# A change to a kernel

A Trainium2 kernel in Tile for eight cores. Each change is traced through the code before it is run; then its result is given, and at the end why.

## The inputs

From the reference program:

~~~python
kernel_name = 'mk_hybrid_d1_jaxref_r4_d764dd'
~~~

The reference program's inputs, by name, type and shape, before any split over the cores:

~~~text
L0_attn_a_x: bfloat16 [2, 2048, 256]
L0_attn_a_W_qkv: bfloat16 [256, 768]
L0_attn_a_b_qkv: bfloat16 [768]
L0_attn_a_ln_w: bfloat16 [256]
L0_attn_a_ln_b: bfloat16 [256]
L0_attn_b_W_q: bfloat16 [256, 256]
L0_attn_b_b_q: bfloat16 [256]
L0_attn_b_W_k: bfloat16 [256, 256]
L0_attn_b_b_k: bfloat16 [256]
L0_attn_b_W_v: bfloat16 [256, 256]
L0_attn_b_b_v: bfloat16 [256]
L0_attn_b_W_o: bfloat16 [256, 256]
L0_attn_b_b_o: bfloat16 [256]
L0_ffn_Wg: bfloat16 [256, 8]
L0_ffn_bg: bfloat16 [8]
L0_ffn_W1: bfloat16 [8, 256, 512]
L0_ffn_b1: bfloat16 [8, 512]
L0_ffn_W2: bfloat16 [8, 512, 256]
L0_ffn_b2: bfloat16 [8, 256]
~~~

## The kernel

This version passes the check below. Lines that stand in the diff are not repeated here, as marked.

~~~python
import ml_dtypes
import numpy as np
import concourse.bass as bass
import concourse.tile as tile
from concourse import mybir
BF = mybir.dt.bfloat16
F32 = mybir.dt.float32
U32 = mybir.dt.uint32
ALU = mybir.AluOpType
ACTF = mybir.ActivationFunctionType
AX = mybir.AxisListType
T = 2048
D = 256
C = 256
E = 8
H = 512
def input_shard_spec():
    return {}
def _tables():
    a = np.arange(128)[:, None]
    b = np.arange(128)[None, :]
    band = ((b >= a - 64) & (b <= a - 1)).astype(np.float32) / 128.0
    tri = np.zeros((128, 128), np.float32)
    tri[:64, :64] = (b >= a)[:64, :64] / 128.0
    ident = np.eye(128, dtype=np.float32)
    blk = (a // 16 == b // 16).astype(np.float32)
    blk17 = np.repeat((a // 16 == np.arange(8)[None, :]).astype(np.float32), 17, axis=1)
# ... lines 28 to 54 stand in the diff
        nc.scalar.preload_act_table_set("gelu_and_others")
# ... lines 56 to 74 stand in the diff
        bva = cp.tile([128, D], BF, name="bva")
        bvb = cp.tile([128, D], BF, name="bvb")
        bob = cp.tile([128, D], BF, name="bob")
        bgb = cp.tile([128, E], BF, name="bgb")
# ... lines 79 to 117 stand in the diff
        blk = shared[:, 384:512]
        blk17 = shared[:, 512:648]
        ones = cp.tile([1, 128], BF, name="ones")
        nc.vector.memset(ones[:], 1.0)
        warm = cp.tile([128, 256], BF, name="warm")
        nc.vector.memset(warm[:], 0.0)
        sBs = [cp.tile([64, 128], BF, name=f"sB{i}") for i in range(2)]
        for sb in sBs:
            nc.gpsimd.memset(sb[:], 0.0)
        mhalf = cp.tile([128, 2], F32, name="mhalf")
        nc.vector.memset(mhalf[:], -0.5)
        bvd = cp.tile([128, 2, D], F32, name="bvd")
        def warm_up(n):
# ... lines 131 to 141 stand in the diff
                pt = ps_m.tile([128, 2, D], BF, name="pt_w", tag="m")
                for k in range(2):
                    for o in range(2):
                        nc.tensor.transpose(
                            pt[:, k, 128 * o : 128 * o + 128], wraw[:, i, o, 128 * k : 128 * k + 128], ident
                        )
                nc.vector.tensor_copy(wT[:, i], pt[:])
                yield
        def evac(eng, dst, src):
            if eng == "act":
                nc.scalar.copy(dst, src)
            else:
                nc.vector.tensor_copy(dst, src)
        def ln_stats(srcs, tag):
            n = len(srcs)
            mv = wp.tile([128, n, 2], F32, name="mv", tag="mv" + tag)
            rs = wp.tile([128, n], F32, name="rs", tag="rs" + tag)
            bs = wp.tile([128, n, 6], F32, name="bs", tag="bs" + tag)
            for i, s in enumerate(srcs):
                nc.vector.bn_stats(bs[:, i], s)
            for i in range(n):
                nc.vector.bn_aggr(mv[:, i], bs[:, i])
            nc.vector.tensor_scalar_add(rs[:], mv[:, :, 1], 1e-5)
            nc.gpsimd.tensor_tensor(rs[:], rs[:], mhalf[:, 0:n], ALU.pow)
            return mv, rs
        def normalize(dst, src, mv, rs, i):
            nc.vector.tensor_scalar(dst, src, mv[:, i, 0:1], rs[:, i : i + 1], ALU.subtract, ALU.mult)
# ... lines 169 to 180 stand in the diff
            xns = []
            for n in range(2):
# ... lines 183 to 200 stand in the diff
                pq = ps_m.tile([128, C], F32, name="pq", tag="m")
                for k in range(2):
                    nc.tensor.matmul(
# ... lines 204 to 213 stand in the diff
                        pk[:], wqkv[:, k, 256 + 128 * j : 384 + 128 * j], xnT[:, k, b, :],
# ... lines 215 to 223 stand in the diff
                m = 128 if n < 2 else 64
                pv = ps_m.tile([128, D], F32, name="pv", tag="m")
                for k in range(2):
                    nc.tensor.matmul(
                        pv[0:m], xnT[:, k, b, 128 * n : 128 * n + m], wqkv[:, k, 512:768],
                        start=(k == 0), stop=(k == 1),
# ... lines 230 to 235 stand in the diff
                for k in range(2):
                    nc.tensor.matmul(
                        sc[:, 0:128], kT[:, k, 128 * n : 128 * n + 128], qT[:, k, 128 * n : 128 * n + 128],
                        start=(k == 0), stop=(k == 1),
                    )
                for k in range(2):
                    nc.tensor.matmul(
# ... lines 243 to 262 stand in the diff
                self.xT = wp.tile([128, 2, C], BF, name="xT")
                self.G = wp.tile([128, 2, 8], F32, name="G")
# ... lines 265 to 271 stand in the diff
                        nc.tensor.matmul(
                            pl[:, n], xT[:, k, 128 * n : 128 * n + 128], wg[:, k], start=(k == 0), stop=(k == 1)
                        )
                lg = wp.tile([128, 2, 8], F32, name="lg")
                nc.vector.tensor_tensor(lg[:], pl[:], bgb[:].unsqueeze(1).broadcast_to([128, 2, 8]), ALU.add)
                top = wp.tile([128, 2, 8], F32, name="top")
                idx = wp.tile([128, 2, 8], U32, name="idx")
                d = wp.tile([128, 2, 8], F32, name="d")
                for n in range(2):
                    nc.vector.max(top[:, n], lg[:, n])
                nc.vector.tensor_tensor(d[:], top[:], top[:, :, 0:1].broadcast_to([128, 2, 8]), ALU.subtract)
                th = wp.tile([128, 2, 8], F32, name="th")
                nc.scalar.activation(th[:], d[:], ACTF.Tanh, scale=0.1)
                for n in range(2):
# ... lines 286 to 291 stand in the diff
                nc.vector.tensor_scalar(ex[:], ex[:], 2.0, -1.0, ALU.mult, ALU.add)
                z = wp.tile([128, 2], F32, name="z")
                nc.vector.reduce_sum(z[:], ex[:], axis=AX.X)
                den = wp.tile([128, 2], F32, name="den")
                nc.vector.scalar_tensor_tensor(den[:], z[:], 1e-9, ex[:, :, 1], ALU.mult, ALU.add)
                nc.vector.tensor_scalar_add(den[:], den[:], 1.0)
# ... lines 298 to 326 stand in the diff
                for jp in range(2):
                    ph = ps_h.tile([128, 2, C], F32, name="ph", tag="ph")
                    for j in range(2):
                        hb = 2 * jp + j
                        for k in range(2):
                            nc.tensor.matmul(
                                ph[:, j], w1[:, e, k, 128 * hb : 128 * hb + 128], self.xT[:, k],
                                start=(k == 0), stop=(k == 1),
                            )
                    for j in range(2):
                        hb = 2 * jp + j
# ... lines 338 to 367 stand in the diff
            for g in range(2):
                nc.gpsimd.tensor_copy(vv[:, :, g, 128:129], dec[:, 0:2].unsqueeze(2))
            kf = wp.tile([128, 2, D], BF, name="kf")
            for n in range(2):
                pkv = ps_m.tile([128, 2, D], F32, name="pkv", tag="m")
                for k in range(2):
                    nc.tensor.matmul(
                        pkv[:, 0], xT[:, k, 128 * n : 128 * n + 128], wT[:, 1, k, :], start=(k == 0), stop=False
                    )
                nc.tensor.matmul(pkv[:, 0], ones[:], bkr[:], start=False, stop=True)
                for k in range(2):
# ... lines 379 to 385 stand in the diff
                )
            yield
            pkk = ps_m.tile([128, 2, 129], F32, name="pkk", tag="m")
            for g in range(2):
                for n in range(2):
                    nc.tensor.matmul(
                        pkk[:, g], kf[:, n, 128 * g : 128 * g + 128], vv[:, n, g], start=(n == 0), stop=(n == 1)
                    )
            tm = wp.tile([128, 2, 128], F32, name="tm")
            nc.vector.tensor_tensor(
                tm[:], pkk[:, :, 0:128], blk.unsqueeze(1).broadcast_to([128, 2, 128]), ALU.mult
            )
            nc.vector.tensor_copy(comp[b][:, :, 16:17], pkk[:, :, 128:129])
            nc.vector.reduce_sum(
# ... lines 400 to 405 stand in the diff
                for k in range(2):
# ... lines 407 to 415 stand in the diff
                kv[:].rearrange("p g e -> p (g e)"), kvall[b][:].rearrange("p r f -> p f r"), axis=AX.X
            )
            kvb = wp.tile([128, 2, 136], BF, name="kvb")
            nc.vector.tensor_tensor(
                kvb[:].rearrange("p g (h e) -> p g h e", e=17),
# ... lines 421 to 426 stand in the diff
                for g in range(2):
                    nc.tensor.matmul(
# ... lines 429 to 449 stand in the diff
                for g in range(2):
                    nc.tensor.matmul(
                        po[:], oT[:, g, 128 * n : 128 * n + 128], wT[:, 3, g, :], start=(g == 0), stop=(g == 1)
# ... lines 453 to 516 stand in the diff
~~~

## The check

Each version is built for the chip and then run in the instruction-level simulator with its race detector on. The run must end, and the outputs must be finite and agree with the reference within bounds. A version can fail by a data race, a semaphore race, a deadlock, NaN or inf, wrong values, a read of memory that it has not written, or a refusal by the build. The simulator fills memory that was never written with NaN and refuses most reads of bytes that still belong to an earlier tile. Tile gives a tile its slot at its first write; tiles of one tag take their slots in the order in which the code first writes them, while other ready work may be reordered; a deadlock over slots is found when the kernel is built.

## Change 1, to the kernel above

~~~diff
--- before.py
+++ after.py
@@ -28,27 +28,26 @@
     shared = np.concatenate([ident, band, tri, blk, blk17], axis=1).astype(ml_dtypes.bfloat16)
     first = band.copy()
     first[:64] = 0.0
-    mask0 = np.stack([first] + [band] * 7).astype(ml_dtypes.bfloat16)
+    mask0 = np.stack([first] + [band] * 7)
     n = np.arange(8)[:, None] * C + np.arange(C)[None, :]
     dec = np.exp(-n.astype(np.float64) / T)
     decp = np.ascontiguousarray(dec.reshape(8, 2, 128).transpose(0, 2, 1)).astype(np.float32)
     decp = np.concatenate([decp, (1e-6 / decp.astype(np.float64)).astype(np.float32)], axis=2)
-    iota = np.tile(np.arange(8, dtype=np.float32)[None, :], (128, 1))
-    return shared, mask0, decp, iota
+    iota = np.tile(np.arange(8, dtype=np.float32)[None, None, :], (8, 128, 1))
+    mine = np.concatenate([decp, iota, mask0.astype(np.float32)], axis=2)
+    return shared, np.ascontiguousarray(mine)
 def kernel(tc, ins, outs):
     nc = tc.nc
     x = ins["L0_attn_a_x"]
     out = outs[0]
-    shared_np, mask0_np, decp_np, iota_np = _tables()
+    shared_np, mine_np = _tables()
     shared_d = nc.inline_tensor(shared_np, name="c_shared")
-    mask0_d = nc.inline_tensor(mask0_np, name="c_mask0")
-    decp_d = nc.inline_tensor(decp_np, name="c_dec")
-    iota_d = nc.inline_tensor(iota_np, name="c_iota")
+    mine_d = nc.inline_tensor(mine_np, name="c_mine")
     from contextlib import ExitStack
     with ExitStack() as st:
         cp = st.enter_context(tc.sbuf_pool(name="const", bufs=1))
         wp = st.enter_context(tc.sbuf_pool(name="work", bufs=2))
-        hp = st.enter_context(tc.sbuf_pool(name="hid", bufs=3))
+        hp = st.enter_context(tc.sbuf_pool(name="hid", bufs=9))
         ps_h = st.enter_context(tc.psum_pool(name="psh", bufs=2))
         ps_o = st.enter_context(tc.psum_pool(name="pso", bufs=2))
         ps_m = st.enter_context(tc.psum_pool(name="psm", bufs=4))
@@ -56,19 +55,19 @@
         pid = nc.sync.partition_id()
         row0 = pid * C
         haloff = ((pid + 7) % 8) * C + 192
-        xs = cp.tile([128, 2, 2, D], BF, name="xs")
+        xs = [cp.tile([128, 2, D], BF, name=f"xs{b}") for b in range(2)]
         halo = cp.tile([128, D], BF, name="halo")
         wqkv = cp.tile([128, 2, 768], BF, name="wqkv")
         shared = cp.tile([128, 648], BF, name="shared")
-        mask0 = cp.tile([128, 128], BF, name="mask0")
-        brow = cp.tile([48, 128], BF, name="brow")
-        dec = cp.tile([128, 4], F32, name="dec")
+        mine = cp.tile([128, 140], F32, name="mine")
+        dec, iota, mask0 = mine[:, 0:4], mine[:, 4:12], mine[:, 12:140]
+        browa = cp.tile([6, 128], BF, name="browa")
+        brow = cp.tile([34, 128], BF, name="brow")
         wg = cp.tile([128, 2, E], BF, name="wg")
         w1 = cp.tile([128, E, 2, H], BF, name="w1")
         w2 = cp.tile([128, E, 4, D], BF, name="w2")
         b2 = cp.tile([8, D], BF, name="b2")
         wraw = cp.tile([128, 4, 2, D], BF, name="wraw")
-        iota = cp.tile([128, 8], F32, name="iota")
         bkr = cp.tile([1, D], BF, name="bkr")
         lnw = cp.tile([128, D], BF, name="lnw")
         lnb = cp.tile([128, D], BF, name="lnb")
@@ -79,39 +78,37 @@
         def bcast(name, n, lo=0):
             return ins[name][:].unsqueeze(0)[:, lo : lo + n].broadcast_to([128, n])
         nc.scalar.dma_start(out=shared[:], in_=shared_d[:, :])
+        nc.scalar.dma_start(out=browa[0:6, :], in_=ins["L0_attn_a_b_qkv"].rearrange("(j p) -> j p", p=128))
         nc.scalar.dma_start(out=wqkv[:], in_=ins["L0_attn_a_W_qkv"].rearrange("(k p) n -> p k n", p=128))
-        nc.scalar.dma_start(out=brow[32:38, :], in_=ins["L0_attn_a_b_qkv"].rearrange("(j p) -> j p", p=128))
         nc.scalar.dma_start(out=brow[0:32, :], in_=ins["L0_ffn_b1"].rearrange("e (j p) -> (e j) p", p=128))
-        nc.scalar.dma_start(out=brow[38:40, :], in_=ins["L0_attn_b_b_q"].rearrange("(j p) -> j p", p=128))
-        nc.scalar.dma_start(out=bva[:], in_=bcast("L0_attn_a_b_qkv", D, 512))
-        nc.scalar.dma_start(out=lnw[:], in_=bcast("L0_attn_a_ln_w", D))
-        nc.scalar.dma_start(out=lnb[:], in_=bcast("L0_attn_a_ln_b", D))
+        nc.scalar.dma_start(out=brow[32:34, :], in_=ins["L0_attn_b_b_q"].rearrange("(j p) -> j p", p=128))
+        nc.gpsimd.dma_start(out=bva[:], in_=bcast("L0_attn_a_b_qkv", D, 512))
+        nc.gpsimd.dma_start(out=lnb[:], in_=bcast("L0_attn_a_ln_b", D))
+        nc.gpsimd.dma_start(out=lnw[:], in_=bcast("L0_attn_a_ln_w", D))
         for b in range(2):
             nc.sync.dma_start(
-                out=xs[:, b], in_=x[b, bass.ds(row0, C), :].rearrange("(n p) d -> p n d", p=128)
+                out=xs[b][:], in_=x[b, bass.ds(row0, C), :].rearrange("(n p) d -> p n d", p=128)
             )
             nc.sync.dma_start(out=halo[64 * b : 64 * b + 64, :], in_=x[b, bass.ds(haloff, 64), :])
-        nc.sync.dma_start(out=mask0[:], in_=mask0_d[bass.ds(pid, 1), :, :].rearrange("o p f -> p (o f)"))
-        nc.sync.dma_start(out=dec[:], in_=decp_d[bass.ds(pid, 1), :, :].rearrange("o p f -> p (o f)"))
+        nc.sync.dma_start(out=mine[:], in_=mine_d[bass.ds(pid, 1), :, :].rearrange("o p f -> p (o f)"))
         nc.sync.dma_start(out=wg[:], in_=ins["L0_ffn_Wg"].rearrange("(k p) e -> p k e", p=128))
+        nc.sync.dma_start(out=bgb[:], in_=bcast("L0_ffn_bg", E))
         for e in range(0, E, 2):
             nc.sync.dma_start(
                 out=w1[:, e : e + 2], in_=ins["L0_ffn_W1"][e : e + 2].rearrange("e (k p) h -> p e k h", p=128)
             )
             if e == 0:
-                nc.sync.dma_start(out=bgb[:], in_=bcast("L0_ffn_bg", E))
-                nc.sync.dma_start(out=iota[:], in_=iota_d[:, :])
                 nc.sync.dma_start(out=b2[:], in_=ins["L0_ffn_b2"][:, :])
             nc.sync.dma_start(
                 out=w2[:, e : e + 2], in_=ins["L0_ffn_W2"][e : e + 2].rearrange("e (k p) d -> p e k d", p=128)
             )
+        nc.sync.dma_start(out=bvb[:], in_=bcast("L0_attn_b_b_v", D))
+        nc.sync.dma_start(out=bob[:], in_=bcast("L0_attn_b_b_o", D))
+        nc.sync.dma_start(out=bkr[:], in_=ins["L0_attn_b_b_k"][:].unsqueeze(0))
         for i, nm in enumerate("qkvo"):
             nc.sync.dma_start(
                 out=wraw[:, i], in_=ins["L0_attn_b_W_" + nm].rearrange("(o p) c -> p o c", p=128)
             )
-        nc.sync.dma_start(out=bkr[:], in_=ins["L0_attn_b_b_k"][:].unsqueeze(0))
-        nc.sync.dma_start(out=bvb[:], in_=bcast("L0_attn_b_b_v", D))
-        nc.sync.dma_start(out=bob[:], in_=bcast("L0_attn_b_b_o", D))
         ident = shared[:, 0:128]
         band = shared[:, 128:256]
         tri = shared[0:64, 256:320]
@@ -131,11 +128,12 @@
             pw = ps_h.tile([128, 256], F32, name="pwarm", tag="ph")
             for i in range(n):
                 nc.tensor.matmul(pw[:], warm[:, 0:128], warm[:], start=True, stop=True)
-        bcol = cp.tile([128, 40], F32, name="bcol")
-        def bias_cols():
-            pt = ps_m.tile([128, 40], BF, name="pt_b", tag="m")
-            nc.tensor.transpose(pt[:], brow[0:40, :], ident[0:40, 0:40])
-            nc.vector.tensor_copy(bcol[:], pt[:])
+        bqk = cp.tile([128, 6], F32, name="bqk")
+        bcol = cp.tile([128, 34], F32, name="bcol")
+        def bias_cols(dst, src, n):
+            pt = ps_m.tile([128, n], BF, name="pt_b", tag="m")
+            nc.tensor.transpose(pt[:], src[:], ident[0:n, 0:n])
+            nc.vector.tensor_copy(dst[:], pt[:])
         wT = cp.tile([128, 4, 2, D], BF, name="wT")
         def weight_T():
             for i in range(4):
@@ -169,12 +167,15 @@
         xnT = cp.tile([128, 2, 2, 320], BF, name="xnT")
         def halo_ln():
             mv, rs = ln_stats([halo[:]], "h")
+            yield
             hn = wp.tile([128, D], BF, name="hn")
             normalize(hn[:], halo[:], mv, rs, 0)
+            yield
             pt = ps_m.tile([128, 2, 128], BF, name="pt_h", tag="m")
             for k in range(2):
                 nc.tensor.transpose(pt[:, k], hn[:, 128 * k : 128 * k + 128], ident)
             nc.scalar.copy(xnT[:, :, :, 0:64], pt[:].rearrange("p k (b t) -> p k b t", b=2))
+            yield
         def ln_T(srcs, dst, tag, eng):
             mv, rs = ln_stats(srcs, tag)
             yield
@@ -183,18 +184,23 @@
                 xn = wp.tile([128, D], BF, name="xn", tag=f"xn{n}{tag}")
                 normalize(xn[:], srcs[n], mv, rs, n)
                 xns.append(xn)
+            yield
             pt = ps_m.tile([128, 2, 2, 128], BF, name="pt_x", tag="m")
             for n in range(2):
                 for k in range(2):
                     nc.tensor.transpose(pt[:, k, n], xns[n][:, 128 * k : 128 * k + 128], ident)
-            evac(eng, dst, pt[:].rearrange("p k n t -> p k (n t)"))
+            ptr = pt[:].rearrange("p k n t -> p k (n t)")
+            if eng == "both":
+                nc.vector.tensor_copy(dst[:, 0], ptr[:, 0])
+                nc.scalar.copy(dst[:, 1], ptr[:, 1])
+            else:
+                evac(eng, dst, ptr)
             yield
         x1 = [cp.tile([128, 2, D], F32, name=f"x1_{b}") for b in range(2)]
         def attn_a(b, eng):
-            yield from ln_T([xs[:, b, n] for n in range(2)], xnT[:, :, b, 64:320], "a", eng)
-            xlb = wp.tile([128, 2, D], F32, name="xlb")
-            for n in range(2):
-                nc.gpsimd.tensor_tensor(xlb[:, n], xs[:, b, n], lnb[:], ALU.add)
+            yield from ln_T(
+                [xs[b][:, n] for n in range(2)], xnT[:, :, b, 64:320], "a", "both" if b == 0 else "act"
+            )
             qT = wp.tile([128, 2, C], BF, name="qT")
             kT = wp.tile([128, 2, 320], BF, name="kT")
             for j in range(2):
@@ -204,10 +210,7 @@
                         pq[:], wqkv[:, k, 128 * j : 128 * j + 128], xnT[:, k, b, 64:320],
                         start=(k == 0), stop=(k == 1),
                     )
-                if eng == "act":
-                    nc.scalar.activation(qT[:, j], pq[:], ACTF.Identity, bias=bcol[:, 32 + j : 33 + j])
-                else:
-                    nc.vector.tensor_scalar_add(qT[:, j], pq[:], bcol[:, 32 + j : 33 + j])
+                nc.scalar.activation(qT[:, j], pq[:], ACTF.Identity, bias=bqk[:, j : j + 1])
                 pk = ps_m.tile([128, 320], F32, name="pk", tag="m")
                 for k in range(2):
                     nc.tensor.matmul(
@@ -215,9 +218,9 @@
                         start=(k == 0), stop=(k == 1),
                     )
                 if eng == "act":
-                    nc.scalar.activation(kT[:, j], pk[:], ACTF.Identity, bias=bcol[:, 34 + j : 35 + j])
+                    nc.scalar.activation(kT[:, j], pk[:], ACTF.Identity, bias=bqk[:, 2 + j : 3 + j])
                 else:
-                    nc.vector.tensor_scalar_add(kT[:, j], pk[:], bcol[:, 34 + j : 35 + j])
+                    nc.vector.tensor_scalar_add(kT[:, j], pk[:], bqk[:, 2 + j : 3 + j])
             yield
             v = wp.tile([128, 3, D], BF, name="v")
             for n in range(3):
@@ -230,6 +233,9 @@
                     )
                 nc.vector.tensor_tensor(v[0:m, n], pv[0:m], bva[0:m], ALU.add)
             yield
+            xlb = wp.tile([128, 2, D], F32, name="xlb")
+            for n in range(2):
+                nc.gpsimd.tensor_tensor(xlb[:, n], xs[b][:, n], lnb[:], ALU.add)
             sAs = []
             for n in range(2):
                 sc = ps_m.tile([128, 192], F32, name="sc", tag="m")
@@ -243,20 +249,31 @@
                         sc[0:64, 128:192], kT[:, k, 128 * n + 128 : 128 * n + 192],
                         qT[:, k, 128 * n + 64 : 128 * n + 128], start=(k == 0), stop=(k == 1),
                     )
-                sA = wp.tile([128, 128], BF, name="sA")
+                sA = wp.tile([128, 128], BF, name="sA", tag=f"sA{n}")
                 sAs.append(sA)
-                nc.vector.tensor_tensor(sA[:], sc[:, 0:128], mask0[:] if n == 0 else band, ALU.mult)
+                nc.vector.tensor_tensor(sA[:], sc[:, 0:128], mask0 if n == 0 else band, ALU.mult)
                 nc.vector.tensor_tensor(sBs[n][:, 64:128], sc[0:64, 128:192], tri, ALU.mult)
             yield
+            pos, sts = [], []
             for n in range(2):
                 po = ps_m.tile([128, D], F32, name="po", tag="m")
                 nc.tensor.matmul(po[:], sAs[n][:], v[:, n], start=True, stop=False)
                 nc.tensor.matmul(po[:], sBs[n][:], v[0:64, n + 1], start=False, stop=True)
-                mv, rs = ln_stats([po[:]], f"o{n}")
-                t = wp.tile([128, D], F32, name="t_o")
-                nc.vector.scalar_tensor_tensor(t[:], po[:], mv[:, 0, 0:1], lnw[:], ALU.subtract, ALU.mult)
-                nc.vector.scalar_tensor_tensor(x1[b][:, n], t[:], rs[:, 0:1], xlb[:, n], ALU.mult, ALU.add)
-                yield
+                pos.append(po)
+            yield
+            for n in range(2):
+                sts.append(ln_stats([pos[n][:]], f"o{n}"))
+            ts = []
+            for n in range(2):
+                t = wp.tile([128, D], F32, name="t_o", tag=f"t_o{n}")
+                nc.vector.scalar_tensor_tensor(t[:], pos[n][:], sts[n][0][:, 0, 0:1], lnw[:], ALU.subtract, ALU.mult)
+                ts.append(t)
+            yield
+            for n in range(2):
+                nc.vector.scalar_tensor_tensor(
+                    x1[b][:, n], ts[n][:], sts[n][1][:, 0:1], xlb[:, n], ALU.mult, ALU.add
+                )
+            yield
         class Ffn:
             def __init__(self, src, dst):
                 self.src, self.dst, self.h = src, dst, {}
@@ -265,7 +282,7 @@
                 self.acc = wp.tile([128, 2, D], F32, name="acc")
             def pre(self, eng):
                 xT, G = self.xT, self.G
-                yield from ln_T([self.src[:, n] for n in range(2)], xT[:], "f", eng)
+                yield from ln_T(self.src, xT[:], "f", eng)
                 pl = ps_m.tile([128, 2, 8], F32, name="pl", tag="m")
                 for n in range(2):
                     for k in range(2):
@@ -286,6 +303,7 @@
                     nc.vector.max_index(idx[:, n], top[:, n], lg[:, n])
                 idf = wp.tile([128, 2, 2], F32, name="idf")
                 nc.vector.tensor_copy(idf[:], idx[:, :, 0:2])
+                yield
                 ex = wp.tile([128, 2, 8], F32, name="ex")
                 nc.vector.tensor_scalar(ex[:], th[:], -1.0, 1.0, ALU.mult, ALU.add)
                 nc.vector.reciprocal(ex[:], ex[:])
@@ -298,29 +316,33 @@
                 g = wp.tile([128, 2, 2], F32, name="g")
                 nc.vector.reciprocal(g[:, :, 0], den[:])
                 nc.vector.tensor_tensor(g[:, :, 1], g[:, :, 0], ex[:, :, 1], ALU.mult)
+                yield
                 Gb = wp.tile([128, 2, 8], BF, name="Gb")
+                g2 = wp.tile([128, 2, 8], F32, name="g2")
                 for n in range(2):
-                    g2 = wp.tile([128, 8], F32, name="g2")
                     nc.vector.tensor_scalar(
-                        G[:, n], iota[:], idf[:, n, 0:1], g[:, n, 0:1], ALU.is_equal, ALU.mult
+                        G[:, n], iota, idf[:, n, 0:1], g[:, n, 0:1], ALU.is_equal, ALU.mult
                     )
                     nc.vector.tensor_scalar(
-                        g2[:], iota[:], idf[:, n, 1:2], g[:, n, 1:2], ALU.is_equal, ALU.mult
-                    )
-                    nc.vector.tensor_tensor(G[:, n], G[:, n], g2[:], ALU.add)
+                        g2[:, n], iota, idf[:, n, 1:2], g[:, n, 1:2], ALU.is_equal, ALU.mult
+                    )
+                nc.vector.tensor_tensor(G[:], G[:], g2[:], ALU.add)
                 nc.gpsimd.tensor_copy(Gb[:], G[:])
                 self.Gb = Gb
                 yield
-            def bias2(self):
+            def bias2(self, ns=(0, 1)):
                 pg = ps_m.tile([8, 2, 128], BF, name="pg", tag="m")
                 for n in range(2):
                     nc.tensor.transpose(pg[:, n], self.Gb[:, n], ident)
                 gT = wp.tile([8, 2, 128], BF, name="gT")
                 nc.vector.tensor_copy(gT[:], pg[:])
+                yield
                 pb = ps_m.tile([128, 2, D], F32, name="pb", tag="m")
-                for n in range(2):
+                lo, hi = ns[0], ns[-1] + 1
+                for n in ns:
                     nc.tensor.matmul(pb[:, n], gT[:, n], b2[:], start=True, stop=True)
-                nc.vector.tensor_tensor(self.acc[:], self.acc[:], pb[:], ALU.add)
+                nc.vector.tensor_tensor(self.acc[:, lo:hi], self.acc[:, lo:hi], pb[:, lo:hi], ALU.add)
+                yield
             def layer1(self, e):
                 hT = hp.tile([128, 4, C], BF, name="hT")
                 self.h[e] = hT
@@ -338,30 +360,28 @@
                         nc.scalar.activation(
                             hT[:, hb], ph[:, j], ACTF.Gelu, bias=bcol[:, 4 * e + hb : 4 * e + hb + 1]
                         )
-            def layer2(self, e):
-                hT = self.h.pop(e)
-                for n in range(2):
+            def layer2(self, e, ns=(0, 1)):
+                hT = self.h[e]
+                for n in ns:
                     po = ps_o.tile([128, D], F32, name="po2", tag="o")
                     for hb in range(4):
                         nc.tensor.matmul(
                             po[:], hT[:, hb, 128 * n : 128 * n + 128], w2[:, e, hb],
                             start=(hb == 0), stop=(hb == 3),
                         )
-                    o = self.dst if e == E - 1 else self.acc
-                    a = self.src if e == 0 else self.acc
-                    nc.vector.scalar_tensor_tensor(
-                        o[:, n], po[:], self.G[:, n, e : e + 1], a[:, n], ALU.mult, ALU.add
-                    )
+                    o = self.dst[n] if e == E - 1 else self.acc[:, n]
+                    a = self.src[n] if e == 0 else self.acc[:, n]
+                    nc.vector.scalar_tensor_tensor(o, po[:], self.G[:, n, e : e + 1], a, ALU.mult, ALU.add)
         x2 = [cp.tile([128, 2, D], F32, name=f"x2_{b}") for b in range(2)]
         x3 = [cp.tile([128, 2, D], F32, name=f"x3_{b}") for b in range(2)]
         x2b = [cp.tile([128, 2, D], F32, name=f"x2b_{b}") for b in range(2)]
-        yo = [cp.tile([128, 2, D], BF, name=f"yo_{b}") for b in range(2)]
+        yo = [cp.tile([128, n * D], BF, name=f"yo_{i}") for i, n in enumerate((2, 1, 1))]
+        every = [cp.tile([128, 8, n * D], BF, name=f"every{i}") for i, n in enumerate((2, 1, 1))]
         comp = [cp.tile([128, 2, 17], F32, name=f"comp{b}") for b in range(2)]
         kvall = [cp.tile([128, 8, 34], F32, name=f"kvall{b}") for b in range(2)]
-        every = [cp.tile([128, 8, 2 * D], BF, name=f"every{b}") for b in range(2)]
         def attn_b(b, gather):
             xT = wp.tile([128, 2, C], BF, name="xTb")
-            yield from ln_T([x2[b][:, n] for n in range(2)], xT[:], "b", "dve")
+            yield from ln_T([x2[b][:, n] for n in range(2)], xT[:], "b", "both")
             for n in range(2):
                 nc.gpsimd.tensor_tensor(x2b[b][:, n], x2[b][:, n], bob[:], ALU.add)
             vv = wp.tile([128, 2, 2, 129], BF, name="vv")
@@ -379,7 +399,7 @@
                     nc.tensor.matmul(
                         pkv[:, 1], xT[:, k, 128 * n : 128 * n + 128], wT[:, 2, k, :], start=(k == 0), stop=(k == 1)
                     )
-                nc.vector.tensor_scalar_max(kf[:, n], pkv[:, 0], 0.0)
+                nc.scalar.activation(kf[:, n], pkv[:, 0], ACTF.Relu)
                 nc.vector.scalar_tensor_tensor(
                     vv[:, n, :, 0:128], pkv[:, 1].rearrange("p (g f) -> p g f", g=2), dec[:, n : n + 1],
                     bvd[:, n].rearrange("p (g f) -> p g f", g=2), ALU.mult, ALU.add,
@@ -400,6 +420,7 @@
                 comp[b][:, :, 0:16], tm[:].rearrange("p g (h e) -> p g e h", e=16), axis=AX.X
             )
             gather(b, kvall[b][:], comp[b][:].rearrange("p g e -> p (g e)"))
+            yield
             qf = wp.tile([128, 2, C], BF, name="qf")
             for j in range(2):
                 pq = ps_m.tile([128, C], F32, name="pqb", tag="m")
@@ -407,9 +428,7 @@
                     nc.tensor.matmul(
                         pq[:], wT[:, 0, k, 128 * j : 128 * j + 128], xT[:, k], start=(k == 0), stop=(k == 1)
                     )
-                nc.vector.tensor_scalar(
-                    qf[:, j], pq[:], bcol[:, 38 + j : 39 + j], 0.0, ALU.add, ALU.max
-                )
+                nc.scalar.activation(qf[:, j], pq[:], ACTF.Relu, bias=bcol[:, 32 + j : 33 + j])
             yield
             kv = wp.tile([128, 2, 17], F32, name="kv")
             nc.vector.reduce_sum(
@@ -421,6 +440,7 @@
                 blk17.rearrange("p (h e) -> p h e", e=17).unsqueeze(1).broadcast_to([128, 2, 8, 17]),
                 kv[:].unsqueeze(2).broadcast_to([128, 2, 8, 17]), ALU.mult,
             )
+            yield
             obs = []
             for n in range(2):
                 pn = ps_m.tile([128, 2, 8, 17], F32, name="pn", tag="m")
@@ -429,21 +449,26 @@
                         pn[:, g], qf[:, g, 128 * n : 128 * n + 128],
                         kvb[:, g].rearrange("p (h e) -> p h e", e=17), start=True, stop=True,
                     )
-                rd = wp.tile([128, 2, 8], F32, name="rd")
+                rd = wp.tile([128, 2, 8], F32, name="rd", tag=f"rd{n}")
                 nc.vector.tensor_scalar_add(rd[:], pn[:, :, :, 16], dec[:, 2 + n : 3 + n])
+                obs.append((pn, rd))
+            for n, (pn, rd) in enumerate(obs):
                 nc.vector.reciprocal(rd[:], rd[:])
-                ob = wp.tile([128, 2, 8, 16], BF, name="ob")
+            for n, (pn, rd) in enumerate(obs):
+                ob = wp.tile([128, 2, 8, 16], BF, name="ob", tag=f"ob{n}")
                 nc.vector.tensor_tensor(
                     ob[:], pn[:, :, :, 0:16], rd[:].unsqueeze(3).broadcast_to([128, 2, 8, 16]), ALU.mult
                 )
-                obs.append(ob)
+                obs[n] = ob
             yield
             pt = ps_m.tile([128, 2, 2, 128], BF, name="pt_ob", tag="m")
             for n in range(2):
                 for g in range(2):
                     nc.tensor.transpose(pt[:, g, n], obs[n][:, g].rearrange("p h e -> p (h e)"), ident)
             oT = wp.tile([128, 2, C], BF, name="oT")
-            nc.vector.tensor_copy(oT[:], pt[:].rearrange("p g n t -> p g (n t)"))
+            ptr = pt[:].rearrange("p g n t -> p g (n t)")
+            nc.vector.tensor_copy(oT[:, 0], ptr[:, 0])
+            nc.scalar.copy(oT[:, 1], ptr[:, 1])
             yield
             for n in range(2):
                 po = ps_m.tile([128, D], F32, name="pw", tag="m")
@@ -453,64 +478,118 @@
                     )
                 nc.vector.tensor_tensor(x3[b][:, n], x2b[b][:, n], po[:], ALU.add)
             yield
-        def run(g):
-            for _ in g:
-                pass
-        def chain(*gs):
-            for g in gs:
-                yield from g
-        def weave(ffn, side, per):
-            side = iter(side)
-            k = 0
-            def some():
-                nonlocal k
-                for _ in range(per[k] if k < len(per) else 0):
-                    next(side, None)
-                k += 1
-            ffn.layer1(0)
-            some()
-            for e in range(1, E):
-                ffn.layer1(e)
-                some()
-                ffn.layer2(e - 1)
-                if e == 1:
-                    ffn.bias2()
-                some()
-            ffn.layer2(E - 1)
-            run(side)
+        def pair(t):
+            return [t[:, n] for n in range(2)]
+        def single(fn):
+            fn()
+            yield
+        def bvd_gen():
+            for n in range(2):
+                nc.gpsimd.tensor_scalar(bvd[:, n], bvb[:], dec[:, n : n + 1], None, ALU.mult)
+            yield
+        ET = mybir.EngineType
         with tc.collective(
             replica_groups=[list(range(8))],
-            shared_outs=[kvall[0][:], kvall[1][:], every[0][:], every[1][:]],
-            sems=4,
-        ) as cc:
+            shared_outs=[kvall[0][:], kvall[1][:], every[0][:], every[1][:], every[2][:]],
+            sems=5,
+        ) as cc, tc.manual_schedule(engines={ET.PE, ET.Activation, ET.DVE, ET.Pool}):
             sems = cc.sems
             def gather(i, dst, src):
                 inc = cc.remote_dma_broadcast_einops(dst, src, remote_sem=sems[i], repeat="R p f -> S p R f")
                 cc.wait_inc(sems[i], inc, acquire=[dst])
-            def ship(b):
-                gather(2 + b, every[b][:], yo[b][:].rearrange("p n d -> p (n d)"))
-                nc.sync.dma_start(
-                    out=out[b].rearrange("(r n p) d -> p r n d", r=8, p=128),
-                    in_=every[b][:].rearrange("p r (n d) -> p r n d", n=2),
-                )
+            def ship(i):
+                gather(2 + i, every[i][:], yo[i][:])
+                if i == 0:
+                    nc.sync.dma_start(
+                        out=out[0].rearrange("(r n p) d -> p r n d", r=8, p=128),
+                        in_=every[0][:].rearrange("p r (n d) -> p r n d", n=2),
+                    )
+                else:
+                    nc.sync.dma_start(
+                        out=out[1].rearrange("(r n p) d -> p r n d", r=8, p=128)[:, :, i - 1], in_=every[i][:]
+                    )
+            yo0 = yo[0][:].rearrange("p (n d) -> p n d", n=2)
+            f = [
+                Ffn(pair(x1[0]), pair(x2[0])),
+                Ffn(pair(x1[1]), pair(x2[1])),
+            ]
+            a0, a1, hl = attn_a(0, "dve"), attn_a(1, "act"), halo_ln()
+            p = [f[0].pre("both"), f[1].pre("act")]
+            w, bd = weight_T(), bvd_gen()
+            bb = [attn_b(0, gather), attn_b(1, gather)]
+            def go(*gs):
+                for g in gs:
+                    next(g, None)
             warm_up(24)
-            bias_cols()
-            halo_ln()
-            a0, a1 = attn_a(0, "act"), attn_a(1, "dve")
-            f = [Ffn(x1[0], x2[0]), Ffn(x1[1], x2[1])]
-            run(a0)
-            p0 = f[0].pre("act")
-            next(p0)
-            for _ in range(3):
-                next(a1)
-            run(p0)
-            for n in range(2):
-                nc.gpsimd.tensor_scalar(bvd[:, n], bvb[:], dec[:, n : n + 1], None, ALU.mult)
-            weave(f[0], chain(a1, weight_T(), f[1].pre("dve")), [1] * 16)
-            f2 = Ffn(x3[0], yo[0])
-            weave(f[1], chain(attn_b(0, gather), f2.pre("dve")), [1] * 16)
-            f3 = Ffn(x3[1], yo[1])
-            weave(f2, chain(attn_b(1, gather), f3.pre("dve")), [1] * 16)
-            ship(0)
-            weave(f3, iter(()), [])
+            go(a0, hl, a1)
+            bias_cols(bqk, browa, 6)
+            go(a0, hl, a0, hl, a0, a1)
+            bias_cols(bcol, brow, 34)
+            go(a0, a0, a0, a1, a0, a1, a0)
+            go(p[0], a1, p[0], p[0], p[0])
+            side = {}
+            def at(slot, *gs):
+                side.setdefault(slot, []).extend(gs)
+            B2 = []
+            def new_ffn(fi, i0):
+                b = f[fi].bias2((0,) if fi == 3 else (0, 1))
+                at(f"B{i0 + 2}", b)
+                at(f"A{i0 + 3}", b)
+            at("A0", p[0], p[0], a1)
+            at("A1", a1)
+            at("B1", a1)
+            at("A2", a1, bd)
+            at("B2", p[1])
+            at("A3", w)
+            at("B3", p[1])
+            at("A4", p[1])
+            at("B4", w)
+            at("A5", w)
+            at("B5", p[1])
+            at("A6", p[1])
+            at("B6", p[1])
+            at("A7", w)
+            new_ffn(0, 0)
+            new_ffn(1, 8)
+            for j in range(2):
+                i0 = 8 * (j + 1)
+                b = bb[j]
+                at(f"B{i0}", b)
+                at(f"A{i0 + 1}", b)
+                at(f"B{i0 + 1}", b)
+                at(f"B{i0 + 2}", b)
+                at(f"B{i0 + 3}", b)
+                at(f"A{i0 + 4}", b)
+                at(f"A{i0 + 5}", b)
+                at(f"B{i0 + 5}", b)
+                at(f"A{i0 + 6}", b)
+                at(f"B{i0 + 6}", b)
+            for i in range(32):
+                fi, e = divmod(i, 8)
+                if e == 0 and fi >= 2:
+                    f.append(Ffn(pair(x3[fi - 2]), pair(yo0) if fi == 2 else [yo[1][:], yo[2][:]]))
+                    pre = f[fi].pre("both")
+                    new_ffn(fi, i)
+                    go(pre, pre)
+                    f[fi - 1].layer2(E - 1)
+                    go(pre)
+                    go(*side.get(f"B{i}", []))
+                    if fi == 3:
+                        ship(0)
+                    f[fi].layer1(0)
+                    go(pre, pre, pre)
+                    continue
+                f[fi].layer1(e)
+                go(*side.get(f"A{i}", []))
+                if i:
+                    fp, ep = divmod(i - 1, 8)
+                    f[fp].layer2(ep, (0,) if fp == 3 else (0, 1))
+                go(*side.get(f"B{i}", []))
+            f[3].layer2(E - 1, (0,))
             ship(1)
+            last = f[3].bias2((1,))
+            for e in range(E):
+                f[3].layer2(e, (1,))
+                if e in (1, 2):
+                    go(last)
+            ship(2)
~~~

### Trace

1. Hunks in order.
- `_tables`: `decp`, `iota` and `mask0` are packed into one `mine`, [8,128,140] fp32. Pool `hid` goes from 3 to 9 bufs.
- Tiles: `xs` becomes two tiles; `mine` is sliced into `dec`, `iota`, `mask0`; `browa` [6,128] and `brow` [34,128] replace the 48-row one.
- Loads are reordered, and three go to the gpsimd queue.
- `bias_cols(dst, src, n)` fills `bqk` and `bcol`.
- `halo_ln` and `ln_T` gain yields; `ln_T` also gains the "both" evacuation.
- `attn_a`: bias indices, per-n tags, and `pos` held over a yield.
- `Ffn`: more yields, `g2` of two rows, `bias2(ns)`, `layer2(e, ns)` with `self.h[e]`, and list-valued src/dst.
- `yo` and `every` split in three.
- `attn_b`: Relu on ACT, extra yields, two live `pn` tiles, split `oT` copy.
- Driver: five semaphores, a manual schedule for PE, Activation, DVE and Pool, and slot tables "A"/"B".

2. Packed table. Widths are 4 + 8 + 128 = 140, and `mine[:, 0:4]`, `[:, 4:12]`, `[:, 12:140]` match the order `[decp, iota, mask0]`. `decp` is 4 wide after its concatenate. All three parts are float32, as is `mine`, so no DMA cast is asked for. `mask0` is now fp32 against PSUM `sc`, giving bf16 `sA`: only one of the inputs is PSUM, which is legal. The values are 0 or 1/128, unchanged. `iota` is used bare as an AP.

3. Bias columns. `b_qkv` has 768/128 = 6 rows in `browa`. `brow` rows 0:32 hold `b1`, rows 32:34 hold `b_q`, so all 34 rows are written. The transposes use `ident[0:n, 0:n]` with n = 6 and 34. The Trainium skill's PSUM page warns that a 2-byte transpose with an odd count misplaces elements; both counts are even. Readers: q uses `bqk[:, j]`, k uses `bqk[:, 2 + j]`, `attn_b` uses `bcol[:, 32 + j]`, gelu uses 0..31. All agree.

4. Does any generator step read before its producer in the new order? `attn_a` segments: s1 stats, s2 normalize, s3 transpose, s4 q/k, s5 v, s6 scores, s7 `po`, s8 stats and `t`, s9 `x1`. `halo_ln` has three.
- First go: a0 s1, hl 1, a1 s1. Then `bqk`.
- Second go: a0 s2, hl 2, a0 s3, hl 3, a0 s4, a1 s2. a0 s4 reads `xnT` columns 0:64, written by hl 3 just before.
- Third go: a0 s5, s6, s7, a1 s3, a0 s8, a1 s4, a0 s9.
- Fourth go: p0 s1 (x1[0] is complete), a1 s5, p0 s2, s3, s4.

5. `pre` has 3 + 3 = 6 segments: to `idf`, to `g`, to `Gb`. "A0" gives p0 s5, s6 and a1 s6. `layer1(0)` needs `xT` (s3, done); `layer2(0)` runs at i=1 and needs `G` (s6, done at i=0). a1 s7, s8, s9 come at A1, B1, A2; p1 s1 at B2 reads x1[1] after A2. p1 occurs at B2, B3, A4, B5, A6, B6: six, all before i=8. `w` occurs at A3, B4, A5, A7: four yields for four weights. `bd` at A2 precedes every `bvd` read.

6. `attn_b` segments: ln_T three, `pkv`, `pkk` plus gather, `qf`, `kvb`, `obs`, `oT`, `x3`: ten. Slots for j=0: B8, A9, B9, B10, B11, A12, A13, B13, A14, B14: ten. B8 follows `f[0].layer2(7)`, issued at i=8, so x2[0] exists. x3[0] is written at B14 and read at i=16. For j=1, B16 is run in the special branch after `f[1].layer2(E - 1)`; x3[1] is written at B22 and read at i=24. No "A16" or "A24" entry exists, so that branch drops nothing.

7. `bias2` has two segments. f0: B2 and A3, after `layer2(0)` at i=1. f1: B10, A11. f2: B18, A19. f3: B26, A27 with ns=(0,), after i=25 wrote `acc[:, 0]`. Could the second half read unwritten `acc[:, 1]`? At the tail, e=0 writes it, e=1 runs the transposes, e=2 the add on `[:, 1:2]`. `pb` is read only at `lo:hi`, the half its matmul wrote. Closed.

8. Slots of `hT`. f3 keeps h0..h7 to the tail, 8 tiles. At i=24 `f[2].layer2(E - 1)` is issued before `f[3].layer1(0)`. The hT of i=31 in a rotation of nine needs that of i=22, consumed at i=23. `self.h[e]` without pop leaves only a Python reference; the release depends on accessors. Growth is 6 × 2 KiB, and the large constants (w1 16 KiB, w2 16 KiB, `every` 16 KiB) leave the total far below 208 KiB. PSUM is 2 + 2 + 4 = 8 banks.

9. Can in-order engines deadlock on ps_m's four slots? They cannot if each slot's last reader precedes, in written order, the fifth live allocation. `obs` holds two `pn` in one segment, with both reads there. No more than three are live, so following written order meets no cycle. Work tags with bufs=2: `mva`, `xn0a`, `v`, `qT` each have one tile for a0 and one for a1, two. `xT`, `G`, `acc` of f2 reuse f0's after its last use at i=8; f3 reuses f1's after i=16. `sBs[n]` of a1 is written at A0, after a0 s7 has read it.

10. Bank collisions. "both" has DVE and ACT reading one PSUM tile; such reads on one bank collide in hardware. Both accesses are to one tile, and same-bank pairs of different engines are serialized by the dependency tracking. The manual schedule sets order, not removal of the waits. The same covers `pkv`, with ACT Relu reading half 0 beside DVE reading half 1, and the `oT` copies.

11. Two accumulation groups per bank: `ph`, `pl`, `sc`, `pkv`, `pkk`, `pn`, and `pb` with `ns=(0, 1)`. Each group ends before the next `start=True`. `first_mm` clears bits, not data, so finished groups survive. The `po` pair sits in separate tiles.

12. Collective. `sems=5`, with indices 0, 1 for kv and 2, 3, 4 for ships; each is used once, so no wait shares increments. `every` shapes: [128,8,512], then [128,8,256] twice, with `yo` 512, 256, 256 wide. Output slices: `[:, :, i - 1]` gives n=0 for i=1, n=1 for i=2. `ship(0)` follows f2's last `layer2`; `ship(1)` follows `layer2(7, (0,))`; `ship(2)` follows e=7. The kv gather at B11 precedes the reduce at A13 in every core's order, so no core waits before its own send. The internals of `wait_inc` under a manual schedule are not printed.

13. `obs[n] = ob` inside `enumerate(obs)` replaces an entry already unpacked; n=1 is still a pair on its turn. Relu on ACT with bias equals the former add then max, and the skill's ScalarE page puts relu in every table set.

14. Weighing. No fault was found. The riskiest new access is f3's row-1 pass at the tail, reading eight retained hidden tiles; it is closed by `bufs=9` and by `f[fi - 1].layer2(E - 1)` preceding `layer1(0)`. Residual doubt rests on the manual schedule together with the remote DMA waits. The forecast is a pass.

Verdict before the run: it passes the check (chance of passing: 85 in 100).

### Result

The version passed the check.

## Why change 1 passed

A near version read memory that it had not written, or went out of bounds:

~~~text
concourse.bass_interp.WorkerFailure: Worker process crashed during simulation: 1 (exit code 1), 2 (exit code 1), 3 (exit code 1), 4 (exit code 1), 5 (exit code 1), 6 (exit code 1), 7 (exit code 1), 8 (exit code 1)
Worker 1 raised RuntimeError: Attempt to read data for sbuf tensor acc_1513 (id: 219) accessed memory that's potentially conflicting with
- acc_209 (line 282, id: 59)
(The other workers' errors are in this exception's `raised`, and on stderr.)
~~~

From that version to this one:

~~~diff
--- before.py
+++ after.py
@@ -331,5 +331,5 @@
                 self.Gb = Gb
                 yield
-            def bias2(self):
+            def bias2(self, ns=(0, 1)):
                 pg = ps_m.tile([8, 2, 128], BF, name="pg", tag="m")
                 for n in range(2):
@@ -339,7 +339,8 @@
                 yield
                 pb = ps_m.tile([128, 2, D], F32, name="pb", tag="m")
-                for n in range(2):
+                lo, hi = ns[0], ns[-1] + 1
+                for n in ns:
                     nc.tensor.matmul(pb[:, n], gT[:, n], b2[:], start=True, stop=True)
-                nc.vector.tensor_tensor(self.acc[:], self.acc[:], pb[:], ALU.add)
+                nc.vector.tensor_tensor(self.acc[:, lo:hi], self.acc[:, lo:hi], pb[:, lo:hi], ALU.add)
                 yield
             def layer1(self, e):
@@ -532,5 +533,5 @@
             B2 = []
             def new_ffn(fi, i0):
-                b = f[fi].bias2()
+                b = f[fi].bias2((0,) if fi == 3 else (0, 1))
                 at(f"B{i0 + 2}", b)
                 at(f"A{i0 + 3}", b)
@@ -587,5 +588,8 @@
             f[3].layer2(E - 1, (0,))
             ship(1)
+            last = f[3].bias2((1,))
             for e in range(E):
                 f[3].layer2(e, (1,))
+                if e in (1, 2):
+                    go(last)
             ship(2)
~~~

The easiest place to break is expert bias 2 of `f[3]`, whose row 1 is deferred. At i=25 `layer2(0, (0,))` writes only `acc[:, 0]`; `acc[:, 1]` is first written in the tail by `layer2(0, (1,))`. `acc` has one tag in `wp` with `bufs=2`, and `f[3]` is the fourth `Ffn`, so its slot still holds an earlier `acc` in row 1.

The near version called `bias2()` at B26 and A27 and added over `self.acc[:]`, both rows. Its message says a read of `acc_1513` met bytes of `acc_209`; the message names no object, but only `Ffn` has a tile named `acc`, and the repair changes which rows are read for `f[3]` alone, so `acc_1513` is the tile of `f[3]` and `acc_209` that of an earlier `Ffn`. The deciding rule, that most reads of bytes still belonging to an earlier tile are refused, comes from the check's statement and this message.

Here `bias2((0,) if fi == 3 else (0, 1))` with `self.acc[:, lo:hi]` reads row 0 only. The tail's `last = f[3].bias2((1,))` steps after e=1 and e=2, once e=0 has written row 1. `pb` is likewise read only in the half its matmul wrote. For `f[0]` to `f[2]`, both rows are written by the first `layer2`, before the add.

The trace in hindsight. The forecast was right. Step 7 decided it: it asked "Could the second half read unwritten `acc[:, 1]`?" and closed it with e=0 writing, e=1 transposing and e=2 adding, and with `lo:hi`. The recounts of segments (nine, six, ten), slot tables and hidden tiles hold. One statement is inexact: step 3 says that a 2-byte transpose with an odd count misplaces elements. The Trainium skill's PSUM page says that an odd count zeroes the half-word after the last element, and that stepped outputs or innermost runs of odd length are what land at other addresses. Both counts here are even, so the step's conclusion stands. Step 14 ranked the retained `hT` tiles as the riskiest access, where the near run shows it was the add into `acc`. Step 8 gave no full space total, and step 12 left `wait_inc` open; the run settles both doubts for the build and the simulator. Behaviour on a chip was not run.

To carry over. When a loop over row halves is split so that one half runs later, check every whole-tile read of the accumulator, bias adds included, against which half its own tile has already written in a reused slot.
